# Output projection of the attention block: number of weight and activation slices multiplied as float32r high/low pairs instead of plain fp32, with the SBUF layout padded to match

A Trainium2 kernel in raw Bass, reviewed for correctness before it was run.

## The reference

~~~python
import numpy as np
import jax
import jax.numpy as jnp
def _softmax(x, axis=-1):
    return jax.nn.softmax(x, axis=axis)
def _gelu(x):
    return jax.nn.gelu(x, approximate=True)
def _silu(x):
    return jax.nn.silu(x)
def _sigmoid(x):
    return jax.nn.sigmoid(x)
def _layernorm(x, axis=-1, eps=1e-05):
    m = jnp.mean(x, axis=axis, keepdims=True)
    v = jnp.var(x, axis=axis, keepdims=True)
    return (x - m) / jnp.sqrt(v + eps)
def _scatter_add(tgt, idx, src, axis=0):
    return tgt.at[idx].add(src)
def _segment_sum(src, seg, n):
    return jax.ops.segment_sum(src, seg, n)
kernel_name = 'mk_audio_tower_d1_tok_audfeat512_r4_2a58a2'
def setup_inputs(seed: int=0):
    np.random.seed(seed)
    _w = jnp.asarray
    def _rec_inputs():
        import jax
        import jax.numpy as jnp
        _rk = jax.random.key(seed)
        x = -0.000392918 + 0.999932 * jax.random.normal(jax.random.fold_in(_rk, 1), (128, 750, 32), jnp.float32)
        return x
    x = _rec_inputs()
    def _L0_tok_setup():
        import jax, jax.numpy as jnp
        import numpy as np
        PATCH_LEN = 16
        STRIDE = 8
        key = jax.random.key(seed)
        k1, k2, k3 = jax.random.split(key, 3)
        B, L, F = (128, 1024, 32)
        d_model = 128
        d_in = PATCH_LEN * F
        x = jax.random.normal(k1, (B, L, F), dtype=jnp.float32)
        W = jax.random.normal(k2, (d_in, d_model), dtype=jnp.float32) / np.sqrt(d_in)
        b = jax.random.normal(k3, (d_model,), dtype=jnp.float32) / np.sqrt(d_in)
        return {'x': x, 'W': W, 'b': b}
    _L0_tok_all = _L0_tok_setup()
    _L0_tok_in = {k: v for k, v in _L0_tok_all.items() if k in ('W', 'b')}
    del _L0_tok_all
    def _L0_attn_setup():
        import jax, jax.numpy as jnp
        import numpy as np
        B, S, D, H, E = (8, 256, 128, 8, 64)
        key = jax.random.key(seed)
        k0, k1, k2, k3, k4 = jax.random.split(key, 5)
        x = jax.random.normal(k0, (B, S, D), dtype=jnp.float32)
        Wq = jax.random.normal(k1, (H, D, E), dtype=jnp.float32) * 0.05
        Wk = jax.random.normal(k2, (H, D, E), dtype=jnp.float32) * 0.05
        Wv = jax.random.normal(k3, (H, D, D), dtype=jnp.float32) * 0.05
        Wlt = jax.random.normal(k4, (H * D, D), dtype=jnp.float32) * 0.05
        return {'x': x, 'Wq': Wq, 'Wk': Wk, 'Wv': Wv, 'Wlt': Wlt}
    _L0_attn_all = _L0_attn_setup()
    _L0_attn_in = {k: v for k, v in _L0_attn_all.items() if k in ('Wq', 'Wk', 'Wv', 'Wlt')}
    del _L0_attn_all
    def _L0_ffn_setup():
        import jax, jax.numpy as jnp
        import numpy as np
        B, S, D, F, E, K = (64, 128, 128, 512, 8, 2)
        key = jax.random.key(seed)
        k0, k1, k2, k3 = jax.random.split(key, 4)
        x = jax.random.normal(k0, (B, S, D), dtype=jnp.float32)
        Wr = jax.random.normal(k1, (D, E), dtype=jnp.float32) * D ** (-0.5)
        br = jnp.zeros((E,), dtype=jnp.float32)
        W1 = jax.random.normal(k2, (E, D, F), dtype=jnp.float32) * D ** (-0.5)
        b1 = jnp.zeros((E, F), dtype=jnp.float32)
        W2 = jax.random.normal(k3, (E, F, D), dtype=jnp.float32) * F ** (-0.5)
        b2 = jnp.zeros((E, D), dtype=jnp.float32)
        return {'x': x, 'Wr': Wr, 'br': br, 'W1': W1, 'b1': b1, 'W2': W2, 'b2': b2}
    _L0_ffn_all = _L0_ffn_setup()
    _L0_ffn_in = {k: v for k, v in _L0_ffn_all.items() if k in ('Wr', 'br', 'W1', 'b1', 'W2', 'b2')}
    del _L0_ffn_all
    return {'x': x, 'L0_tok_W': _L0_tok_in['W'], 'L0_tok_b': _L0_tok_in['b'], 'L0_attn_Wq': _L0_attn_in['Wq'], 'L0_attn_Wk': _L0_attn_in['Wk'], 'L0_attn_Wv': _L0_attn_in['Wv'], 'L0_attn_Wlt': _L0_attn_in['Wlt'], 'L0_ffn_Wr': _L0_ffn_in['Wr'], 'L0_ffn_br': _L0_ffn_in['br'], 'L0_ffn_W1': _L0_ffn_in['W1'], 'L0_ffn_b1': _L0_ffn_in['b1'], 'L0_ffn_W2': _L0_ffn_in['W2'], 'L0_ffn_b2': _L0_ffn_in['b2']}
def reference(x, L0_tok_W, L0_tok_b, L0_attn_Wq, L0_attn_Wk, L0_attn_Wv, L0_attn_Wlt, L0_ffn_Wr, L0_ffn_br, L0_ffn_W1, L0_ffn_b1, L0_ffn_W2, L0_ffn_b2):
    import jax
    import jax.numpy as jnp
    def _L0_tok_ref(x, W, b):
        import jax, jax.numpy as jnp
        import numpy as np
        PATCH_LEN = 16
        STRIDE = 8
        B, L, F = x.shape
        n_patches = (L - PATCH_LEN) // STRIDE + 1
        idx = jnp.arange(n_patches)[:, None] * STRIDE + jnp.arange(PATCH_LEN)[None, :]
        patches = x[:, idx, :]
        patches = patches.reshape(B, n_patches, PATCH_LEN * F)
        return jnp.einsum('bpk,kd->bpd', patches, W) + b
    def _L0_attn_ref(x, Wq, Wk, Wv, Wlt):
        import jax, jax.numpy as jnp
        import numpy as np
        B, S, D, H, E = (8, 256, 128, 8, 64)
        b, s, d = x.shape
        h, _, e = Wq.shape
        q = jnp.einsum('bsd,hde->bhse', x, Wq)
        k = jnp.einsum('bsd,hde->bhse', x, Wk)
        v = jnp.einsum('bsd,hdf->bhsf', x, Wv)
        s_a = jnp.einsum('bhie,bhje->bhij', k, q) / e
        attn = jax.nn.softmax(s_a, axis=-1)
        ax = jnp.einsum('bhtf,bhit->bhfi', v, attn)
        a_x = ax.transpose(0, 2, 1, 3).reshape(b, d, h * s)
        a_flat = a_x.reshape(-1, h * d)
        out = a_flat @ Wlt
        return out.reshape(b, s, d)
    def _L0_ffn_ref(x, Wr, br, W1, b1, W2, b2):
        import jax, jax.numpy as jnp
        import numpy as np
        B, S, D, F, E, K = (64, 128, 128, 512, 8, 2)
        orig_shape = x.shape
        t = x.reshape(-1, orig_shape[-1])
        logits = t @ Wr + br
        gates = jax.nn.softmax(logits, axis=-1)
        top_vals, top_idx = jax.lax.top_k(gates, K)
        top_vals = top_vals / top_vals.sum(axis=-1, keepdims=True)
        onehot = jax.nn.one_hot(top_idx, E, dtype=t.dtype)
        combine = jnp.einsum('tk,tke->te', top_vals, onehot)
        out = jnp.zeros_like(t)
        for e in range(E):
            h = jax.nn.relu(t @ W1[e] + b1[e])
            y = h @ W2[e] + b2[e]
            out = out + combine[:, e:e + 1] * y
        return out.reshape(orig_shape)
    h = _L0_tok_ref(x, L0_tok_W, L0_tok_b)
    h = h + _L0_attn_ref(_layernorm(h, axis=-1), L0_attn_Wq, L0_attn_Wk, L0_attn_Wv, L0_attn_Wlt)
    h = h + _L0_ffn_ref(_layernorm(h, axis=-1), L0_ffn_Wr, L0_ffn_br, L0_ffn_W1, L0_ffn_b1, L0_ffn_W2, L0_ffn_b2)
    return h
_drawn_inputs = setup_inputs
def setup_inputs(seed=0):
    import zlib
    import numpy as np
    out = dict(_drawn_inputs(seed))
    spreads = {'L0_ffn_br': (0.0, 0.1), 'L0_ffn_b1': (0.0, 0.1), 'L0_ffn_b2': (0.0, 0.1)}
    factors = {}
    for name, (base, spread) in spreads.items():
        noise = np.random.default_rng([zlib.crc32(name.encode()), seed]).standard_normal(out[name].shape)
        drawn = base * np.exp(spread * noise) if base else spread * noise
        out[name] = jnp.asarray(drawn.astype(out[name].dtype))
    for name, factor in factors.items():
        out[name] = (out[name] * factor).astype(out[name].dtype)
    return out
~~~

## The kernel before

This version passed the check below.

Parts that the change does not touch are left out, as marked.

~~~python
from contextlib import ExitStack
import concourse.bass as bass
from concourse import mybir
ALU = mybir.AluOpType
ACT = mybir.ActivationFunctionType
F32 = mybir.dt.float32
F32R = mybir.dt.float32r
I32 = mybir.dt.int32
AX_X = mybir.AxisListType.X
P = 128
B, L, FEAT = 128, 750, 32
PATCH, STRIDE = 16, 8
S = (L - PATCH) // STRIDE + 1
D = 128
H, E = 8, 64
NE, FF = 8, 512
FC = FF // P
EPS = 1e-5
T = B * S
ROW = STRIDE * FEAT
NROW = S + 1
KC = ROW // P
GB = 4
NG = B // GB
GT = GB * S
HH = H // 2
UN = 2 * GB
WARM = 4
LAG_S, LAG_T, LAG_TK, LAG_M, LAG_V = 1, 2, 3, 4, 8
CT = 512
NCH = T // CT
RT = CT // P
NT = T // P
TURNS = 4
LAG_P = 2
HL = 6
AC = H * D // P
LW = D + NE + 1
ROWW = D + 2
TT = 512
TR = TT // P
ROOM = T + TT
TILES = 2 * T // TT + NE - 1
SPARE_ROW = NE * ROOM
SPARE = NE - 1
SORTED_ROWS = SPARE_ROW + SPARE * TT
CEIL = -(-SPARE * TR * ROWW // D)
Y_ROWS = 2 * T + (NE + SPARE) * TT
EARLY = 12
WIDE = 32
BY_TENSOR = tuple(range(3, 23, 4))
TBANKS = 4
LOWS, HIGHS = 3, 2
HT = TT // 2
STAR = 5
HALVES = 7
UNITS = T // HT
PAIRED = 2 * HALVES
FULLS = TILES - STAR - HALVES
SEGS = 2 * NE
XRING = 6
WRING = 3
W1B = 2 * FF
WB = FC * 2 * D
SETUP = 9
REST = TILES - STAR
UNROLLED = 4 * XRING
HALF_TILES = tuple(STAR + 1 + 2 * i for i in range(HALVES))
READY = 9
BY_DVE = tuple(c for c in range(NCH) if c not in BY_TENSOR)
TABLE_SET = 9
assert 2 * T % TT == 0 and T % CT == 0 and GT <= 512 and HH * S == GT and H * S * D == S * H * D
def at_least(eng, sem, value):
    if isinstance(value, int) and value <= 0:
        return
    eng.wait_ge(sem, value)
def back(g, k, lag):
    k -= lag
    while k < 0:
        g, k = g - 1, k + UN
    return g, k
def rows_of_tile(n):
    return HT // P if isinstance(n, int) and n in HALF_TILES else TR
def results_sent(n):
    if isinstance(n, int):
        return 16 * sum(rows_of_tile(m) for m in range(n % 2, n + 1, 2))
    return None
SHORT = 16 * HALVES * (TR - HT // P)
def prepared(g, k):
    return UN * (g - 1) + k - 3 if isinstance(g, int) and g < WARM else -1
def exists(g):
    return not isinstance(g, int) or 0 <= g < NG
def build(nc, x, tok_w, tok_b, wq, wk, wv, wlt, wr, br, w1, b1, w2, b2, out):
    ax_dram = nc.dram_tensor("ax_scratch", (T * H * D,), F32, kind="Internal").ap()
    h_dram = nc.dram_tensor("h_scratch", (D, T), F32, kind="Internal").ap()
    sorted_dram = nc.dram_tensor("sorted_scratch", (SORTED_ROWS, ROWW), F32, kind="Internal").ap()
    y_dram = nc.dram_tensor("y_scratch", (Y_ROWS, D), F32, kind="Internal").ap()
    h_turns = h_dram.rearrange("d (r t) -> d r t", r=RT)
    ax_in = ax_dram.rearrange("(b f h i) -> b f h i", f=D, h=H, i=S)
    ax_rows = ax_dram.rearrange("(t c) -> t c", c=H * D)
    x_rows = x.rearrange("b l f -> b (l f)")
    with ExitStack() as ctx, nc.allow_non_contiguous_dma("biases once"):
        def sb(name, shape, dt=F32, stack=ctx):
            return stack.enter_context(nc.sbuf_tensor(name, shape, dt))
        def sem(name):
            return ctx.enter_context(nc.semaphore(name))
        ident = sb("ident", [P, P])
        center = sb("center", [P, P])
        average = sb("average", [P, 1])
        ones = sb("ones", [P, P])
        turnw = sb("turnw", [D, LW])
        before, wrc = turnw[:, 0:P], turnw[:, D:LW]
        closing = ExitStack()
        ylt = sb("ylt", [P, EARLY - 8, RT, D], stack=closing)
        closing.close()
        listing = ExitStack()
        holds = sb("holds", [1, NE, UNITS], stack=listing)
        past = sb("past", [1, REST, SEGS], stack=listing)
        jumps = sb("jumps", [1, REST, SEGS], stack=listing)
        ahead = sb("ahead", [1, REST], stack=listing)
        unit = sb("unit", [1, REST], stack=listing)
        behind = sb("behind", [1, FULLS], stack=listing)
        over = sb("over", [1, FULLS], stack=listing)
        twice = sb("twice", [1, FULLS], stack=listing)
        seg_end = sb("seg_end", [1, SEGS], stack=listing)
        jump = sb("jump", [1, SEGS], stack=listing)
        units = sb("units", [1, NE], stack=listing)
        pairs = sb("pairs", [1, NE], stack=listing)
        few = sb("few", [1, 3], stack=listing)
        odd, odd_by_half, split, whole, broken, odd_from, spare_from = (
            sb(n, [1, 1], stack=listing) for n in ("odd", "odd_by_half", "split", "whole", "broken", "odd_from", "spare_from"))
        listing.close()
        wlt_h = sb("wlt_h", [P, AC, D], F32R)
        wlt_l = sb("wlt_l", [P, AC, D], F32R)
        wlt_f = sb("wlt_f", [P, AC - HL, D])
        last = ExitStack()
        ywide = sb("ywide", [P, WIDE, RT, D], stack=last)
        last.close()
        w1s = sb("w1s", [D, NE, W1B], F32R)
        loading = ExitStack()
        w2room = sb("w2room", [P, NE, WB], stack=loading)
        loading.close()
        w2s = sb("w2s", [P, NE, WB], F32R)
        w2raw, w2split = (t[:].rearrange("p e (c h d) -> p e c h d", c=FC, h=2) for t in (w2room, w2s))
        b2T = sb("b2T", [D, NE])
        wrs = sb("wrs", [D, NE])
        brs = sb("brs", [P, NE])
        before_r = sb("before_r", [P, P], F32R)
        ones_r = sb("ones_r", [P, P], F32R)
        power = sb("power", [P, GB])
        rank = sb("rank", [P, RT, NE])
        hidden = ExitStack()
        hid_h = sb("hid_h", [P, FC, TT], F32R, stack=hidden)
        hid_l = sb("hid_l", [P, FC, TT], F32R, stack=hidden)
        hidden.close()
        arow0 = sb("arow0", [P, RT, H * D])
        raw = arow0[:].rearrange("p r n -> p (r n)")
        hch0 = sb("hch0", [D, CT])
        first = ExitStack()
        tokw = sb("tokw", [P, 2 * KC, D], stack=first)
        tokb = sb("tokb", [D, 1], stack=first)
        pair_h = sb("pair_h", [D, H, D], F32R, stack=first)
        pair_l = sb("pair_l", [D, H, D], F32R, stack=first)
        wv_h = sb("wv_h", [D, H, D], F32R, stack=first)
        wv_l = sb("wv_l", [D, H, D], F32R, stack=first)
        w1last_b = sb("w1last_b", [P, NE // 2 * FF], stack=first)
        xin = sb("xin", [NROW, 2, GB, ROW], stack=first)
        xT = sb("xT", [P, KC, GB, NROW], stack=first)
        hT = sb("hT", [D, GT], stack=first)
        sixes = sb("sixes", [S, GB, 6], stack=first)
        moments = sb("moments", [S, GB, 2], stack=first)
        varA = sb("varA", [S, GB], stack=first)
        rstdA = sb("rstdA", [S, GB], stack=first)
        xcent = sb("xcent", [S, GB, D], stack=first)
        xtok = sb("xtok", [S, GB, D], stack=first)
        xnT = sb("xnT", [D, 2, GT], stack=first)
        xn_h = sb("xn_h", [D, GT], F32R, stack=first)
        xn_l = sb("xn_l", [D, GT], F32R, stack=first)
        xtok_h = sb("xtok_h", [S, 2, GB, D], F32R, stack=first)
        xtok_l = sb("xtok_l", [S, 2, GB, D], F32R, stack=first)
        z = sb("z", [D, GB, H, S], stack=first)
        peak = sb("peak", [S, 2, HH], stack=first)
        cent = sb("cent", [S, 2, HH, S], stack=first)
        expo = sb("expo", [S, 2, HH, S], stack=first)
        total = sb("total", [S, 2, HH], stack=first)
        inv = sb("inv", [S, 2, HH], stack=first)
        prob = sb("prob", [S, 2, HH, S], stack=first)
        probT_h = sb("probT_h", [S, 2, HH, S], F32R, stack=first)
        probT_l = sb("probT_l", [S, 2, HH, S], F32R, stack=first)
        mix_room = w2s[:].rearrange("p e n -> p (e n)")
        mix_h, mix_l = (mix_room[:, j * H * GT:(j + 1) * H * GT].rearrange("d (h b i) -> d h b i", h=H, b=GB)
                        for j in (0, 1))
        sb("clear", [D, 2992], stack=first)
        val = sb("val", [D, 2, GB, HH, S], stack=first)
        hP = sb("hP", [D, RT, GT // RT], stack=first)
        w1last_a = w2room[:].rearrange("p e n -> p (e n)")[:, 2 * H * GT:2 * H * GT + NE // 2 * FF]
        w1last = (w1last_a, w1last_b[:])
        wv_raw = val[:].rearrange("d a b h i -> d (a b h i)")[:, 0:H * D].rearrange("d (h f) -> d h f", h=H)
        first.close()
        h1tok = sb("h1tok", [P, NT, D])
        padi = sb("padi", [1, NE], I32)
        whosei = sb("whosei", [1, TILES], I32)
        wherei = sb("wherei", [1, TILES], I32)
        fillers = sb("fillers", [1, 2, 2])
        real = sb("real", [1, 2, 2], I32)
        second = ExitStack()
        arow = [arow0, sb("arow1", [P, RT, H * D], stack=second)]
        hch = [hch0, sb("hch1", [D, CT], stack=second)]
        aT_h = sb("aT_h", [P, TURNS, CT], F32R, stack=second)
        aT_l = sb("aT_l", [P, TURNS, CT], F32R, stack=second)
        aT_f = sb("aT_f", [P, AC - HL, CT], stack=second)
        h1 = sb("h1", [D, 2, CT], stack=second)
        square = sb("square", [P, RT, D], stack=second)
        sb("behind_tiles", [P, 1072], stack=second)
        lgraw = sb("lgraw", [P, RT, NE + 1], stack=second)
        lean = lgraw[:, :, NE]
        varB = sb("varB", [P, RT], stack=second)
        rstdB = sb("rstdB", [P, 2, RT], stack=second)
        shift = sb("shift", [P, 2, RT], stack=second)
        lg = sb("lg", [P, RT, NE], stack=second)
        eq = sb("eq", [P, RT, NE], stack=second)
        key = sb("key", [P, RT, NE], stack=second)
        one = sb("one", [P, 2, RT, NE], stack=second)
        mask_line = sb("mask_line", [P, 2 * RT, NE], F32R, stack=second)
        mask = mask_line[:, RT - 1:2 * RT - 1]
        upto = sb("upto", [P, RT, NE], F32R, stack=second)
        place = sb("place", [P, RT, NE], stack=second)
        top = sb("top", [P, 12, RT], stack=second)
        base = sb("base", [P, NE], stack=second)
        seat = sb("seat", [P, 2, RT, NE], stack=second)
        posf = sb("posf", [P, 2, RT], stack=second)
        posi = sb("posi", [P, 2, 2, RT], I32, stack=second)
        trow = sb("trow", [P, 2, 2, RT, ROWW], stack=second)
        blank = sb("blank", [P, 2, TR, ROWW], stack=second)
        spare_rows = h1tok[:, NT - CEIL:NT].rearrange("p n d -> p (n d)")[:, 0:SPARE * TR * ROWW].rearrange(
            "p (k r w) -> p k r w", k=SPARE, r=TR)
        ebase = sb("ebase", [P, NE], stack=second)
        held = sb("held", [1, NE], stack=second)
        thresholds = sb("thresholds", [1, UNITS], stack=second)
        len_line = sb("len_line", [1, 2 * SEGS], stack=second)
        seg_start = sb("seg_start", [1, SEGS + 1], stack=second)
        seg_step = sb("seg_step", [1, SEGS], stack=second)
        full_no = sb("full_no", [1, FULLS], stack=second)
        half_no = sb("half_no", [1, HALVES], stack=second)
        to_split = sb("to_split", [1, 3], stack=second)
        star_row = sb("star_row", [1, STAR], stack=second)
        star_who = sb("star_who", [1, STAR], stack=second)
        star = sb("star", [1, NE], stack=second)
        best = sb("best", [1, 2], stack=second)
        second.close()
        third = ExitStack()
        w1t = sb("w1t", [D, 2, W1B], F32R, stack=third)
        tin = sb("tin", [P, XRING, TR, ROWW], stack=third)
        w2t = sb("w2t", [P, WRING, WB], F32R, stack=third)
        x_both = sb("x_both", [D, 2, 2, TT], F32R, stack=third)
        x_h, x_l = x_both[:, :, 0], x_both[:, :, 1]
        yT = sb("yT", [D, 2, TT], stack=third)
        ytok = sb("ytok", [P, 2, TR, D], stack=third)
        third.close()
        fourth = ExitStack()
        sb("tile_room", [P, 2 * W1B + WRING * WB + XRING * TR * ROWW + 6 * TT + 2 * TR * D], stack=fourth)
        yearly = sb("yearly", [P, 8, RT, D], stack=fourth)
        early = [room[:, s] for room, n in ((yearly, 8), (ylt, EARLY - 8)) for s in range(n)]
        low_in = early + [ywide[:, s] for s in range(NCH - EARLY)]
        high_in = [ywide[:, s] for s in range(NCH - EARLY, WIDE)]
        high_in += early[0:NCH - len(high_in)]
        fourth.close()
        bank = [ctx.enter_context(nc.psum_tensor(f"bank{i}", [P, 512], F32))[:] for i in (0, 1)]
        pair_ps = ctx.enter_context(nc.psum_tensor("pair_ps", [P, 1024], F32))
        bank += [pair_ps[:, 0:512], pair_ps[:, 512:1024]]
        bank += [ctx.enter_context(nc.psum_tensor(f"bank{i}", [P, 512], F32))[:] for i in (4, 5, 6, 7)]
        front_ps, score_ps, probT_ps, mix_ps, val_ps = bank[0:2], bank[2:4], bank[4:6], bank[6], bank[7]
        opening_x, opening_z = ((front_ps[1], bank[2]), (bank[4], bank[5])), (front_ps[1], bank[2], bank[3], bank[4])
        turn_ps, proj_ps, count_ps = (bank[0], bank[1], bank[4], bank[7]), bank[6], bank[5]
        hl_ps = pair_ps[:].rearrange("p (a n) -> p a n", a=2)[:, :, 0:2 * LW].rearrange("p a (b w) -> p a b w", b=2)
        tok_ps = [hl_ps[:, r // 2, r % 2, 0:D] for r in range(RT)]
        xt_ps, hid_ps, y_ps, yt_ps = bank[0], (bank[1], bank[4], bank[7], bank[2]), (bank[6], bank[5]), bank[3]
        sum_ps = hid_ps
        ws_small, ws_tok, ws_qk, ws_v, ws_lt, ws_1 = (sem(n) for n in (
            "ws_small", "ws_tok", "ws_qk", "ws_v", "ws_lt", "ws_1"))
        ws_2 = [sem(f"ws_2_{e}") for e in range(NE)]
        cs = sem("cs")
        qkT_done, qkT_kept, pair_done, pair_kept = (sem(n) for n in ("qkT_done", "qkT_kept", "pair_done", "pair_kept"))
        split_v, split_lt, high_kept, low_kept, split_c = (sem(n) for n in (
            "split_v", "split_lt", "high_kept", "low_kept", "split_c"))
        ws_b1, ws_last, w1_based, ws_b2 = (sem(n) for n in ("ws_b1", "ws_last", "w1_based", "ws_b2"))
        x_in = [sem("x_in0"), sem("x_in1")]
        hp_kept = sem("hp_kept")
        xT_done, xT_kept, h_done, h_kept, h_out = (sem(n) for n in ("xT_done", "xT_kept", "h_done", "h_kept", "h_out"))
        htok_done, sixes_kept, moments_kept, var_kept, xcent_kept, rstd_kept, xtok_kept = (sem(n) for n in (
            "htok_done", "sixes_kept", "moments_kept", "var_kept", "xcent_kept", "rstd_kept", "xtok_kept"))
        xnT_kept, xnh_kept, xnl_kept, xn_done, xtokh_kept, xtokl_kept = (sem(n) for n in (
            "xnT_kept", "xnh_kept", "xnl_kept", "xn_done", "xtokh_kept", "xtokl_kept"))
        z_done, z_kept = sem("z_done"), sem("z_kept")
        score_done, peak_kept, cent_kept, exp_kept, total_kept, inv_kept = (sem(n) for n in (
            "score_done", "peak_kept", "cent_kept", "exp_kept", "total_kept", "inv_kept"))
        prob_kept, probT_done, probTh_kept, probTl_kept = (sem(n) for n in (
            "prob_kept", "probT_done", "probTh_kept", "probTl_kept"))
        mix_done, mixh_kept, mixl_kept, val_done, val_kept = (sem(n) for n in (
            "mix_done", "mixh_kept", "mixl_kept", "val_done", "val_kept"))
        val_out = [sem("val_out0"), sem("val_out1")]
        a_in = [sem("a_in0"), sem("a_in1")]
        h_in = [sem("h_in0"), sem("h_in1")]
        aT_done, aTh_kept, aTl_kept, proj_done, h1_kept = (sem(n) for n in (
            "aT_done", "aTh_kept", "aTl_kept", "proj_done", "h1_kept"))
        wrc_done, wrc_kept, lean_kept, square_kept, var2_kept, rstd2_kept, shift_kept = (sem(n) for n in (
            "wrc_done", "wrc_kept", "lean_kept", "square_kept", "var2_kept", "rstd2_kept", "shift_kept"))
        route, mask_kept, gap_kept, gapexp_kept, count_done, posi_kept = (sem(n) for n in (
            "route", "mask_kept", "gap_kept", "gapexp_kept", "count_done", "posi_kept"))
        trow_kept, res_done, res_kept, goal_kept = (sem(n) for n in (
            "trow_kept", "res_done", "res_kept", "goal_kept"))
        scattered = [sem("scattered0"), sem("scattered1")]
        passed, padi_kept, table_set, ready_kept = (sem(n) for n in (
            "passed", "padi_kept", "table_set", "ready_kept"))
        table, pads_in, spares_in = (sem(n) for n in ("table", "pads_in", "spares_in"))
        tile_in = [sem(f"tile_in{i}") for i in range(XRING)]
        w1_in = [sem("w1_in0"), sem("w1_in1")]
        w2_in = [sem(f"w2_in{i}") for i in range(WRING)]
        xt_done, xh_kept, xl_kept = (sem(n) for n in ("xt_done", "xh_kept", "xl_kept"))
        hid_done, hidh_kept, hidl_kept, part_done = (sem(n) for n in ("hid_done", "hidh_kept", "hidl_kept", "part_done"))
        yT_kept, yt_done, ytok_kept = (sem(n) for n in ("yT_kept", "yt_done", "ytok_kept"))
        y_out = [sem("y_out0"), sem("y_out1")]
        low_landed = [sem(f"low_landed{i}") for i in range(-(-NCH // LOWS))]
        high_landed = [sem(f"high_landed{i}") for i in range(-(-NCH // HIGHS))]
        dve_low, dve_sum, pe_low, pe_sum, pe_sum_kept, real_kept, out_sent = (sem(n) for n in (
            "dve_low", "dve_sum", "pe_low", "pe_sum", "pe_sum_kept", "real_kept", "out_sent"))
        Z_FIRST = {6: 9, 7: 11}
        Z_MID = {2: 5, 3: 7, 5: 8}
        Z_THEN = {1: 4, 2: 6, 6: 10}
        NR = 25
        block = ctx.enter_context(nc.Block())
        mm = nc.tensor.matmul
        def three(dst, wh, wl, vh, vl, start, stop):
            mm(dst, wh, vh, start=start, stop=False)
            mm(dst, wh, vl, start=False, stop=False)
            return mm(dst, wl, vh, start=False, stop=stop)
        def steps_first(eng, step):
            for g in range(WARM):
                for k in range(UN):
                    step(g, k, g // 2, g % 2)
            with eng.Fori(WARM // 2, NG // 2 - 1) as i:
                for q in (0, 1):
                    for k in range(UN):
                        step(2 * i + q, k, i, q)
            for g in (NG - 2, NG - 1):
                for k in range(UN):
                    step(g, k, NG // 2 - 1, g % 2)
            for k in range(LAG_V):
                step(NG, k, NG // 2, 0)
        def steps_second(eng, chunk):
            chunk(0, 0, 0, True)
            for n in range(NE // 2):
                chunk(2 * n + 1, n, 1, True)
                chunk(2 * n + 2, n + 1, 0, True)
            with eng.Fori(NE // 2, (NCH - 3) // 2) as i:
                chunk(2 * i + 1, i, 1, True)
                chunk(2 * i + 2, i + 1, 0, True)
            chunk(NCH - 2, (NCH - 3) // 2, 1, True)
            chunk(NCH - 1, (NCH - 1) // 2, 0, False)
        def tiles(eng, step):
            for n in range(UNROLLED):
                step(n, n // XRING, n % XRING)
            with eng.Fori(UNROLLED // XRING, (TILES - 2) // XRING) as i:
                for q in range(XRING):
                    step(XRING * i + q, i, q)
            for n in range((TILES - 2) // XRING * XRING, TILES + 1):
                step(n, n // XRING, n % XRING)
        def landed_with(c, together):
            return 16 * min(together, NCH - c // together * together)
        def is_tile(n):
            return not isinstance(n, int) or 0 <= n < TILES
        def pool_waits(*waits):
            for sm, v in waits:
                at_least(nc.gpsimd, sm, v)
            nc.gpsimd.sem_inc(passed, 1)
        def lay_pads(eng, experts):
            eng.wait_ge(padi_kept, 1)
            for e in experts:
                row = eng.value_load(padi[0:1, e:e + 1], min_val=e * ROOM, max_val=e * ROOM + T)
                eng.dma_start(sorted_dram[bass.ds(row, TT), :].rearrange("(p r) w -> p r w", p=P),
                              blank[:, e // (NE // 2)]).then_inc(pads_in, 16)
        def first_part_computed(eng):
            eng.wait_ge(h_out, 16 * NG)
            eng.wait_ge(val_kept, H * NG)
        def first_part_over(eng):
            eng.wait_ge(h_out, 16 * NG)
            for half in (0, 1):
                eng.wait_ge(val_out[half], 16 * NG)
        @block.sync
        def _(sp):
            def load_x(g, i, q):
                at_least(sp, xT_done, KC * (g - 1))
                if isinstance(g, int):
                    src = x_rows[g * GB:(g + 1) * GB, 0:NROW * ROW]
                else:
                    src = x_rows[bass.ds(g * GB, GB), 0:NROW * ROW]
                sp.dma_start(xin[:, q], src.rearrange("b (r c) -> r b c", c=ROW)).then_inc(x_in[q], 16)
            def store_h(g):
                at_least(sp, hp_kept, g + 1)
                n = GT // RT
                dst = h_turns[:, :, g * n:(g + 1) * n] if isinstance(g, int) else h_turns[:, :, bass.ds(g * n, n)]
                sp.dma_start(dst, hP[:]).then_inc(h_out, 16)
            def load_a(c, i, q):
                at_least(sp, aT_done, AC * (c - 1))
                if isinstance(c, int):
                    rows, cols = ax_rows[c * CT:(c + 1) * CT, :], h_turns[:, :, c * P:(c + 1) * P]
                else:
                    rows, cols = ax_rows[bass.ds(c * CT, CT), :], h_turns[:, :, bass.ds(c * P, P)]
                sp.dma_start(arow[q][:], rows.rearrange("(p r) n -> p r n", p=P)).then_inc(a_in[q], 16)
                at_least(sp, h1_kept, c - 1)
                sp.dma_start(hch[q][:].rearrange("d (r p) -> d r p", r=RT), cols).then_inc(h_in[q], 16)
            load_x(0, 0, 0)
# ... lines 413 to 417 left out
            def step(g, k, i, q):
# ... lines 419 to 423 left out
                if isinstance(g, int) and g == NG - 1 and k == 0:
                    sp.wait_ge(low_kept, NE)
                    for half in (0, 1):
                        sp.wait_ge(val_out[half], 16 * (CT // GT + 1))
                    load_a(0, 0, 0)
                gv, h = back(g, k, LAG_V)
# ... lines 430 to 515 left out
            def load_y(c, slot, first, landed):
                sp.dma_start(slot, y_dram[first + c * CT:first + (c + 1) * CT, :].rearrange("(p r) d -> p r d", p=P)
                             ).then_inc(landed, 16)
            for half in (0, 1):
# ... lines 520 to 539 left out
        def _(pool):
# ... lines 541 to 646 left out
            for half in (0, 1):
                lay(pool.iota(trow[:, half, :, :, D:D + 1].bitcast(I32), pattern=[[-T, 2], [1, RT]],
                              base=T + (half - 2) * CT, channel_multiplier=RT))
            lay(pool.memset(trow[:, :, :, :, D - 1:D], 1.0))
            lay(pool.memset(blank[:], 0.0))
# ... lines 652 to 656 left out
            LAID = laid[0]
# ... lines 658 to 717 left out
        def _(act):
            A = nc.scalar.activation
# ... lines 720 to 809 left out
            def keep_aTh(c, j):
                m = AC * c + j
                at_least(act, aT_done, m + 1)
                at_least(act, proj_done, m - TURNS + 1)
                dst = aT_h[:, j % TURNS] if j < HL else aT_f[:, j - HL]
                A(dst, turn_ps[j % TURNS][:], ACT.Copy).then_inc(aTh_kept, 1)
            def keep_logits(c):
# ... lines 817 to 913 left out
            def send(c):
# ... lines 915 to 920 left out
                else:
                    act.wait_ge(dve_sum, BY_DVE.index(c) + 1)
                act.dma_start(out[c * CT:(c + 1) * CT, :].rearrange("(p r) d -> p r d", p=P), h1tok[:, c * RT:(c + 1) * RT]
                              ).then_inc(out_sent, 16)
            for c in range(NCH):
# ... lines 926 to 928 left out
        def _(dve):
            V = nc.vector
# ... lines 931 to 971 left out
            def split_rest(k):
# ... lines 973 to 980 left out
                if k == 2:
                    dve.wait_ge(split_lt, 1)
                    V.tensor_tensor(wlt_l[:], lt, wlt_h[:].bitcast(F32), ALU.subtract).then_inc(split_lt, 1)
                    V.tensor_copy(wlt_f[:], lt[:, HL:AC]).then_inc(split_lt, 1)
                if k == 3:
                    dve.wait_ge(ws_v, 16)
# ... lines 987 to 1103 left out
            def weigh(c, q):
# ... lines 1105 to 1114 left out
                V.reciprocal(top[:, 7], top[:, 6]).then_inc(route, 1)
                V.tensor_scalar(mine, mine, 2 * CT, None, ALU.add)
                link(c, V.tensor_tensor(top[:, 8:10], top[:, 10:12], top[:, 3].unsqueeze(1).to_broadcast(both), ALU.max))
                V.tensor_tensor(trow[:, q, :, :, D + 1:D + 2].rearrange("p k r o -> p k (r o)"), top[:, 8:10],
# ... lines 1119 to 1130 left out
            V.tensor_copy(turnw[:, 0:D], ident[:]).then_inc(wrc_kept, 1)
            for j in range(HL):
                keep_aTl(0, j)
            first_part_over(dve)
# ... lines 1135 to 1165 left out
            CHOSEN = 16
            def chunk(c, i, q, more):
# ... lines 1168 to 1171 left out
                for j in range(AC):
                    if j == 4:
                        keep_var2(c)
                    if more and 0 < j < HL:
                        keep_aTl(c + 1, j)
                    if j == 0 and after_first:
# ... lines 1178 to 1332 left out
        def _(pe):
# ... lines 1334 to 1460 left out
            def turn_a(c, j, q):
# ... lines 1462 to 1467 left out
                if j >= TURNS:
                    at_least(pe, aTl_kept, HL * c + j - TURNS + 1)
                elif j + TURNS < HL:
                    at_least(pe, aTl_kept, HL * (c - 1) + j + TURNS + 1)
                else:
                    at_least(pe, aTh_kept, m - TURNS + 1)
# ... lines 1474 to 1476 left out
            def project(c, j):
# ... lines 1478 to 1480 left out
                at_least(pe, aTh_kept, m + 1)
                if j >= HL:
                    mm(proj_ps[:], wlt_f[:, j - HL], aT_f[:, j - HL], start=False, stop=j == AC - 1).then_inc(proj_done, 1)
                    return
                at_least(pe, aTl_kept, HL * c + j + 1)
                three(proj_ps[:], wlt_h[:, j], wlt_l[:, j], aT_h[:, j % TURNS], aT_l[:, j % TURNS],
                      j == 0, False).then_inc(proj_done, 1)
# ... lines 1488 to 1613 left out
_INS = ['x', 'L0_tok_W', 'L0_tok_b', 'L0_attn_Wq', 'L0_attn_Wk', 'L0_attn_Wv', 'L0_attn_Wlt', 'L0_ffn_Wr',
        'L0_ffn_br', 'L0_ffn_W1', 'L0_ffn_b1', 'L0_ffn_W2', 'L0_ffn_b2']
def kernel(**inputs):
# ... lines 1617 to 1622 left out
    for name in _INS:
        a = _np.ascontiguousarray(inputs[name])
        arrays[f"in_{name}_dram"] = a
        args.append(nc.dram_tensor(f"in_{name}_dram", a.shape, _mybir.dt.from_np(a.dtype), kind="ExternalInput").ap())
    args.append(nc.dram_tensor("out_0_dram", (T, D), F32, kind="ExternalOutput").ap())
# ... lines 1628 to 1631 left out
~~~

## The change

The output projection contracts 1024 columns in eight slices of 128. The first HL slices go through three float32r matmuls on high and low parts, and the rest go through one fp32 matmul. The change moves one more slice to the float32r path by raising HL from 6 to 7, which trades TensorE work for one more VectorE subtraction per chunk. The fp32 tensors `wlt_f` and `aT_f` shrink by one slice each, and two unused tensors take up the freed room so that every later SBUF address stays where it was.

~~~diff
--- before.py
+++ after.py
@@ -32,9 +32,9 @@
 RT = CT // P
 NT = T // P
 TURNS = 4
 LAG_P = 2
-HL = 6
+HL = 7
 AC = H * D // P
 LW = D + NE + 1
 ROWW = D + 2
 TT = 512
@@ -132,8 +132,9 @@
         listing.close()
         wlt_h = sb("wlt_h", [P, AC, D], F32R)
         wlt_l = sb("wlt_l", [P, AC, D], F32R)
         wlt_f = sb("wlt_f", [P, AC - HL, D])
+        sb("beside_weights", [P, D])
         last = ExitStack()
         ywide = sb("ywide", [P, WIDE, RT, D], stack=last)
         last.close()
         w1s = sb("w1s", [D, NE, W1B], F32R)
@@ -208,8 +209,9 @@
         hch = [hch0, sb("hch1", [D, CT], stack=second)]
         aT_h = sb("aT_h", [P, TURNS, CT], F32R, stack=second)
         aT_l = sb("aT_l", [P, TURNS, CT], F32R, stack=second)
         aT_f = sb("aT_f", [P, AC - HL, CT], stack=second)
+        sb("beside_tiles", [P, CT], stack=second)
         h1 = sb("h1", [D, 2, CT], stack=second)
         square = sb("square", [P, RT, D], stack=second)
         sb("behind_tiles", [P, 1072], stack=second)
         lgraw = sb("lgraw", [P, RT, NE + 1], stack=second)
~~~

## The check

The check is the build for the chip, then a run in the instruction-level simulator with its race detector on. The run must end, and the outputs must be finite and agree with the reference within bounds. The ways it can end:

A. it passes
B. a data race: two accesses to the same memory (SBUF, PSUM or DRAM) that nothing orders, a PSUM bank conflict among them
C. a semaphore race: a wait that different increments can meet, or an increment or clear that is not ordered with a wait and can change what the wait sees
D. deadlock or hang: instructions wait on each other for ever, whether the build finds the cycle, the simulator stops, or the run times out
E. NaN or inf turns up in an output or on the way
F. wrong values: finite, but they differ from the reference by more than the check allows
G. a read of memory that was never written or still holds another tile's data, or an access out of bounds
H. the build refuses the kernel: no space, an operand or instruction that the hardware rules do not allow, or a check of the builder such as low-precision accumulation
I. the chip stops the program with an error

## The review, before the run

With AC = 8 and TURNS = 4, slice j = 6 moves from `aT_f` to ring slot 2 of `aT_h` and `aT_l`. Only j = 7 stays in fp32.

**Layout.**
- `wlt_f` goes from 256 to 128 floats and `beside_weights` adds 128. `aT_f` goes from 1024 to 512 and `beside_tiles` adds 512.
- Each filler is on its neighbour's stack, so `ywide`, `w1s`, `h1`, `behind_tiles` and all later overlays keep their addresses.
- The tail of the `listing` tensors fell inside the old `wlt_f` range. It now falls on `wlt_f` and the filler, and the same ordering covers it.
- Nothing reads the fillers.

**Indices.** `lt[:, HL:AC]` is one slice and matches `wlt_f`. `wlt_f[:, j - HL]` and `aT_f[:, j - HL]` are index 0 at j = 7. `wlt_h` and `wlt_l` already hold all eight slices.

**PSUM `turn_ps[2]`.**
- The old contents are (c-1, 6), which ACT and now DVE read.
- For j = 2, 2 + 4 < 7 selects `HL * (c - 1) + j + TURNS + 1` = 7(c-1)+7, exactly the low part of (c-1, 6).
- j = 3 takes the `aTh_kept` branch with value 8c. That is right, because only ACT reads (c-1, 7).
- j = 4..7 wait for 7c+1..7c+4, the low parts of slices 0..3.

**SBUF slot 2 of `aT_h` and `aT_l`.**
- ACT writes (c, 6) after `proj_done` reaches 8c+3, so `project(c, 2)` is over.
- It writes (c+1, 2) after 8c+7, so `project(c, 6)` is over. That projection now waits for `aTl_kept` at 7c+7, so DVE's read of the high part is ordered too.
- The low write should follow `aTh_kept`. The body of `keep_aTl` is not shown but serves the other slices unchanged.

**Single slot of `aT_f`.** (c+1, 7) is written after `proj_done` 8c+12, beyond `project(c, 7)` at 8c+8.

**Counts.** DVE produces HL increments per chunk: `range(HL)` for chunk 0, then `0 < j < HL` plus j = 0, whose call is in a part not shown. Every visible use of `aTl_kept` is written in HL. The total is 161, produced in order by one engine.

**Accumulation group.** `start` is set at j = 0 and `stop` at j = 7, which is still fp32. float32r and fp32 already shared this bank.

**Chunk 0.** `keep_aTl(0, 6)` runs before `first_part_over(dve)`. It uses the same ring slot as `keep_aTl(0, 2)`, so it overwrites no new part of the first phase's memory. It needs `project(0, 2)`, which needs only earlier low parts.

**Least trusted place.** DVE now blocks at j = 6 of `chunk(c)` until ACT has kept (c+1, 6), which needs `turn_a(c+1, 6)` and `project(c+1, 2)`.
- A cycle would arise if PE or ACT, ahead of that slice, waited for routing work of chunk c that DVE does after this point. Such a wait was harmless with HL = 6, because DVE's last low part was then at j = 5.
- The rest of the chunk bodies is not shown.
- `keep_var2(c)` sits at j = 4, ahead of the new wait. The added PE wait, `project(c+1, 6)` on the low part, comes after all the turns if projection trails by LAG_P = 2.
- No visible wait closes a loop, and stalling slice 6 on late routing would be an odd schedule.

**Numerics.** One more slice drops only the low-by-low product, as six slices already did. A near-tie in the top-2 choice could flip, but the size of the rounding barely changes.

Chances: A 79%, B 3%, C 1%, D 10%, E 1%, F 4%, G 1%, H 1%, I 0%.

Forecast: A

## The result

The version passed the check.

## An earlier try

An earlier version of this change read memory that it had not written, or went out of bounds:

~~~text
RuntimeError: Attempt to read data for sbuf tensor x_both (id: 131) accessed memory that's potentially conflicting with
  - h1 (line 104, 
~~~

From that version to this one:

~~~diff
--- before.py
+++ after.py
@@ -127,18 +127,19 @@
         units = sb("units", [1, NE], stack=listing)
         pairs = sb("pairs", [1, NE], stack=listing)
         few = sb("few", [1, 3], stack=listing)
         odd, odd_by_half, split, whole, broken, odd_from, spare_from = (
             sb(n, [1, 1], stack=listing) for n in ("odd", "odd_by_half", "split", "whole", "broken", "odd_from", "spare_from"))
         listing.close()
         wlt_h = sb("wlt_h", [P, AC, D], F32R)
         wlt_l = sb("wlt_l", [P, AC, D], F32R)
         wlt_f = sb("wlt_f", [P, AC - HL, D])
+        sb("beside_weights", [P, D])
         last = ExitStack()
         ywide = sb("ywide", [P, WIDE, RT, D], stack=last)
         last.close()
         w1s = sb("w1s", [D, NE, W1B], F32R)
         loading = ExitStack()
         w2room = sb("w2room", [P, NE, WB], stack=loading)
         loading.close()
         w2s = sb("w2s", [P, NE, WB], F32R)
         w2raw, w2split = (t[:].rearrange("p e (c h d) -> p e c h d", c=FC, h=2) for t in (w2room, w2s))
@@ -203,18 +204,19 @@
         wherei = sb("wherei", [1, TILES], I32)
         fillers = sb("fillers", [1, 2, 2])
         real = sb("real", [1, 2, 2], I32)
         second = ExitStack()
         arow = [arow0, sb("arow1", [P, RT, H * D], stack=second)]
         hch = [hch0, sb("hch1", [D, CT], stack=second)]
         aT_h = sb("aT_h", [P, TURNS, CT], F32R, stack=second)
         aT_l = sb("aT_l", [P, TURNS, CT], F32R, stack=second)
         aT_f = sb("aT_f", [P, AC - HL, CT], stack=second)
+        sb("beside_tiles", [P, CT], stack=second)
         h1 = sb("h1", [D, 2, CT], stack=second)
         square = sb("square", [P, RT, D], stack=second)
         sb("behind_tiles", [P, 1072], stack=second)
         lgraw = sb("lgraw", [P, RT, NE + 1], stack=second)
         lean = lgraw[:, :, NE]
         varB = sb("varB", [P, RT], stack=second)
         rstdB = sb("rstdB", [P, 2, RT], stack=second)
         shift = sb("shift", [P, 2, RT], stack=second)
         lg = sb("lg", [P, RT, NE], stack=second)
~~~

## Which parts matter

Each of these was run through the same check:

- the change without its part at lines 36 to 36 (from `HL = 6`) of the kernel before: passed the check
- the change without its part at lines 136 to 136 (from `last = ExitStack()`) of the kernel before: read memory that it had not written, or went out of bounds ("RuntimeError: Attempt to read data for sbuf tensor w1s (id: 36) accessed memory that's potentially conflicting with /   - units (line 104, ")
- the change without its part at lines 212 to 212 (from `h1 = sb("h1", [D, 2, CT], stack=second)`) of the kernel before: read memory that it had not written, or went out of bounds ("RuntimeError: Attempt to read data for sbuf tensor x_both (id: 132) accessed memory that's potentially conflicting with /   - h1 (line 104, ")

## Why

The full change passed. The kernel with the two fillers and `HL = 6` also passed, so the fillers do no harm alone. Removing either filler while `HL = 7` stays fails, so both are needed once `wlt_f` and `aT_f` shrink.

**The listing tensors over the weights.** The `listing` stack is closed before `wlt_h` is allocated, so both start at the same address. `wlt_h` and `wlt_l` take 1,024 floats each, and `wlt_f` now takes 128, ending at 2,176. If each size is rounded up to eight floats, `units` begins exactly at 2,176 and the last listing tensor ends at 2,256. Without `sb("beside_weights", [P, D])`, `w1s` would begin at 2,176, under `units`. The run without that line reported `w1s` against `units`. The rounding is an inference: unrounded sizes would end `units` at 2,163, below `w1s`, and the message names `units`. With the filler, `w1s` stays at 2,304.

**The second part under the third.** Counted from the common start of the two stacks, `x_both` covers 8,240 to 10,288, its two halves meeting at 9,264. With `sb("beside_tiles", [P, CT])`, `h1` starts at 9,728 and meets only the second half. Without it, `h1` starts at 9,216 and meets the first half too, and more of the second. The run without that line reported `x_both` against `h1`, as did the earlier try, which lacked both fillers. `behind_tiles` ends at 12,336, exactly where `ytok` ends. Without the filler, `lgraw` and its neighbours would also slide under `ytok`; the part of the message that is shown does not name them.

**Turn banks.** Slice 6 uses `turn_ps[2]`, and for this slice DVE now reads the bank as well as ACT. `elif j + TURNS < HL:` now takes j = 2, and `HL * (c - 1) + j + TURNS + 1` gives 7c, the low part of slice 6 of the chunk before. At j = 3 the `aTh_kept` branch gives 8c, the copy of slice 7. A literal 6 left in that test would make j = 2 wait for ACT's copy alone (not run); whether another wait of PE, such as the one in `project(c-1, 6)`, would still hold it behind DVE's read cannot be told from the lines shown.

**Ring slots.** `at_least(act, proj_done, m - TURNS + 1)` makes ACT write slice 6 only after `project(c, 2)`, and slice 2 of the next chunk only after `project(c, 6)`. `project(c, 6)` waits for `HL * c + j + 1` = 7c + 7, so the low part is in place. The one slot of `aT_f` is rewritten at `proj_done` 8c + 12, past `project(c, 7)` at 8c + 8.

**Weights and the accumulation group.** `wlt_l` was already computed for all eight slices, and `lt[:, HL:AC]` follows HL. Slice 0 starts the group and slice 7 stops it, still in fp32.

**DVE's later wait.** `if more and 0 < j < HL:` makes DVE wait for slice 6 of the next chunk at j = 6. The passing run shows no deadlock.

**What the evidence does not settle.** Ring slot 2 now has its last use at slice 6 of the last chunk, and its bytes lie under `w2t`. The wait that holds back the `w2t` load is in lines left out; only the pass shows that it is sufficient. The exact pair of accesses behind the `x_both` message is not shown, nor why the earlier try reported `x_both` rather than `w1s`. The numeric margin is not shown.

## On a chip

The pass says nothing of speed or of the rounding that float32r gives one more slice on silicon; nothing shown measures either. By the Trainium skill's page "PSUM — Partial Sum Buffer", reads by ScalarE and VectorE of the same bank and quadrant at the same time are also a hardware error, so the order of ACT's copy and DVE's subtraction on the turn banks matters there; the body of `keep_aTl` is left out, and only the pass speaks for it.

## The review in hindsight

The forecast was right. The deciding steps were the layout step, that the fillers keep `w1s`, `h1` and all later overlays at their addresses, and the worked values of the `aTl_kept`, `aTh_kept` and `proj_done` waits for slice 6. The runs with a filler left out confirm the first: they fail at `w1s` against `units` and at `x_both` against `h1`.

Two steps were thinner than they look. "The tail of the `listing` tensors fell inside the old `wlt_f` range" was given without extents, so it did not show that the tail really passes the shrunken `wlt_f` or that the filler holds the rest. The shapes give both: about 2,256 floats against 2,176 without the filler and 2,304 with it.

The review also did not ask what later lies over ring slot 2, whose last use moved from slice 2 to slice 6. Its bytes belong to `w2t` in the third part. The order there rests on lines left out, so it could only have been listed as open.

The 10 per cent on a deadlock at j = 6 was a fair doubt, since the other engines' chunk bodies are not printed.

## What to carry to other kernels

When a constant shrinks an SBUF tensor, add up the extents of everything that shares those bytes at another time, and of everything allocated after it. Here two tensors that no instruction touches were each necessary, because an overlay on one side of the shrunken tensor kept its length while the other side moved down. When a slice moves from a one-reader path to a two-reader path, recompute each wait guarding its bank and ring slot, and check that every such wait whose value depends on the constant is written in it and not in its old value.
